# A change to a kernel

A Trainium2 kernel in Tile. Each change is traced through the code before it is run; then its result is given, and at the end why.

## The inputs

The reference program's inputs, by name, type and shape:

~~~text
x: float32 [4096, 512]
adj: int32 [4096, 4096]
L0_gnn_WQ: float32 [512, 512]
L0_gnn_WK: float32 [512, 512]
L0_gnn_WV: float32 [512, 512]
L0_gnn_we: float32 [1, 64]
L0_gnn_be: float32 [1]
L1_gnn_W_self: float32 [512, 512]
L1_gnn_b_self: float32 [512]
L1_gnn_W_nb: float32 [512, 512]
L1_gnn_b_nb: float32 [512]
L1_gnn_W_comb: float32 [1024, 512]
L1_gnn_b_comb: float32 [512]
~~~

## The kernel

This version passes the check below. Parts that the changes do not touch are left out, as marked.

~~~python
from contextlib import ExitStack
import concourse.bass as bass
import concourse.tile as tile
from concourse import mybir
from concourse.bass import ds, ts
from concourse.masks import make_identity
from concourse._compat import with_exitstack
F32 = mybir.dt.float32
BF16 = mybir.dt.bfloat16
I32 = mybir.dt.int32
AF = mybir.ActivationFunctionType
ALU = mybir.AluOpType
AX = mybir.AxisListType
PSUM = bass.MemoryType.PSUM
DRAM = bass.MemoryType.DRAM
P = 128
D = 512
NC = D // P
H = 8
HD = D // H
EPS = 1e-5
NEG = -1.0e30
FLOOR = -1.0e29
TIE = -(2.0**-25)
def layernorm(nc, pool, x, xn, n):
    st = pool.tile([P, n, 6], F32, tag="ln_st", name="ln_st")
    mv = pool.tile([P, n, 2], F32, tag="ln_mv", name="ln_mv")
# ... lines 28 to 30 left out
    v = pool.tile([P, n], F32, tag="ln_v", name="ln_v")
    nc.vector.tensor_scalar(v, mv[:, :, 1], EPS, None, ALU.add)
    s = pool.tile([P, n], F32, tag="ln_s", name="ln_s")
    nc.scalar.activation(s, v, AF.Sqrt)
    r = pool.tile([P, n], F32, tag="ln_r", name="ln_r")
    nc.vector.reciprocal(r, s)
    c = pool.tile([P, n], F32, tag="ln_c", name="ln_c")
# ... lines 38 to 45 left out
def split3(nc, pool, src, d1, d2, d3, shape):
    nc.scalar.copy(d1, src)
    r = pool.tile(shape, F32, tag="split_r", name="split_r")
    nc.vector.tensor_tensor(r, src, d1, ALU.subtract)
    nc.scalar.copy(d2, r)
    nc.vector.tensor_tensor(d3, r, d2, ALU.subtract)
# ... lines 52 to 69 left out
):
    nc = tc.nc
    N = x.shape[0]
    KT = N // P
    TB = 4
    NB = KT // TB
    CH = 512
    NCH = N // CH
    HALF = N // 2
    G8 = 8
    NG = KT // G8
    GPH = NG // 2
    QCH = 1024
    dram = ctx.enter_context(tc.tile_pool(name="dram", bufs=1, space=DRAM))
    qT_d = dram.tile([2, KT, P, 2, P], F32, tag="qT_d", name="qT_d")
    kT_d = dram.tile([2, P, N], F32, tag="kT_d", name="kT_d")
    vS_d = dram.tile([P, KT, 4, 3, HD], BF16, tag="vS_d", name="vS_d")
    mT_d = dram.tile([KT, P, KT, P], BF16, tag="mT_d", name="mT_d")
    x1_d = dram.tile([N, D], F32, tag="x1_d", name="x1_d")
    cpool = ctx.enter_context(tc.tile_pool(name="const", bufs=1))
    ident = cpool.tile([P, P], F32, tag="ident", name="ident")
    make_identity(nc, ident)
    identb = cpool.tile([P, P], BF16, tag="identb", name="identb")
    nc.vector.tensor_copy(identb, ident)
    deg = cpool.tile([P, KT, N // QCH], F32, tag="deg", name="deg")
    with ExitStack() as l0:
        rpool = l0.enter_context(tc.tile_pool(name="resident", bufs=1))
        kT = rpool.tile([P, 2, N], F32, tag="kT", name="kT")
        vS = rpool.tile([P, KT, 4, 3, HD], BF16, tag="vS", name="vS")
        e_all = rpool.tile([P, KT, H], F32, tag="e_all", name="e_all")
        with ExitStack() as pa:
            wp = pa.enter_context(tc.tile_pool(name="w", bufs=1))
            ap = pa.enter_context(tc.tile_pool(name="a", bufs=2))
            pst = pa.enter_context(tc.tile_pool(name="pst", bufs=2, space=PSUM))
            psm = pa.enter_context(tc.tile_pool(name="psm", bufs=4, space=PSUM))
            pse = pa.enter_context(tc.tile_pool(name="pse", bufs=1, space=PSUM))
            def load_x(b):
                xt = ap.tile([P, TB, D], F32, tag="xt", name="xt")
                nc.sync.dma_start(
                    xt, x[ds(b * TB * P, TB * P), :].rearrange("(t p) f -> p t f", p=P)
                )
                return xt
            nxt = load_x(0)
            ws = []
            for name, w in (("wq", wqT), ("wk", wkT), ("wv", wvT)):
                t = wp.tile([P, NC, D], F32, tag=name, name=name)
# ... lines 116 to 118 left out
            web = wp.tile([P, 2], F32, tag="web", name="web")
            nc.gpsimd.memset(web, 0.0)
            for j in range(2):
                nc.gpsimd.dma_start(
                    web[j * HD : (j + 1) * HD, j : j + 1], we.rearrange("o d -> d o")
                )
            beb = wp.tile([P, 1], F32, tag="beb", name="beb")
            nc.gpsimd.dma_start(beb, be.rearrange("(o d) -> o d", o=1).to_broadcast([P, 1]))
            for b in range(NB):
                xt = nxt
                if b + 1 < NB:
                    nxt = load_x(b + 1)
                xn = ap.tile([P, TB, D], F32, tag="xn", name="xn")
                layernorm(nc, ap, xt, xn, TB)
                hT = ap.tile([P, NC, TB * P], F32, tag="hT", name="hT")
                for t in range(TB):
                    pt = pst.tile([P, NC, P], F32, tag="pt", name="pt")
# ... lines 136 to 138 left out
                qst = ap.tile([P, NC, TB * P], F32, tag="qst", name="qst")
                kst = ap.tile([P, 2, TB * P], F32, tag="kst", name="kst")
                for w_s, isq in ((wq_s, True), (wk_s, False)):
                    for e in range(NC):
                        pm = psm.tile([P, TB * P], F32, tag="pm", name="pm")
                        for c in range(NC):
                            nc.tensor.matmul(
                                pm,
                                w_s[:, c, ts(e, P)],
                                hT[:, c, :],
# ... lines 149 to 151 left out
                        if isq:
                            nc.vector.tensor_copy(qst[:, e, :], pm)
                        elif e < 2:
                            nc.vector.tensor_copy(kT[:, e, ts(b, TB * P)], pm)
                        else:
                            nc.scalar.copy(kst[:, e - 2, :], pm)
                for g in range(2):
                    for t in range(TB):
# ... lines 160 to 165 left out
                vst = ap.tile([P, TB, 4, 3, HD], BF16, tag="vst", name="vst")
                for t in range(TB):
                    pm = psm.tile([P, H, HD], F32, tag="pm", name="pv")
                    for c in range(NC):
                        nc.tensor.matmul(
                            pm,
                            hT[:, c, ts(t, P)],
                            wv_s[:, c, :],
# ... lines 174 to 176 left out
                    for g in range(2):
                        dst = vS[:, b * TB + t] if g == 0 else vst[:, t]
                        split3(
                            nc, ap, pm[:, 4 * g : 4 * g + 4, :],
                            dst[:, :, 0, :], dst[:, :, 1, :], dst[:, :, 2, :],
                            [P, 4, HD],
                        )
                    pe = pse.tile([P, H], F32, tag="pe", name="pe")
# ... lines 185 to 196 left out
        with ExitStack() as pb:
            bp = pb.enter_context(tc.tile_pool(name="b", bufs=2))
            b3 = pb.enter_context(tc.tile_pool(name="b3", bufs=3))
            ps_s = pb.enter_context(tc.tile_pool(name="ps_s", bufs=2, space=PSUM))
            ps_t = pb.enter_context(tc.tile_pool(name="ps_t", bufs=2, space=PSUM))
            ps_a = pb.enter_context(tc.tile_pool(name="ps_a", bufs=2, space=PSUM))
            def load_tile(g, qt):
                qT = bp.tile([P, 2, P], F32, tag="qT", name="qT")
                nc.sync.dma_start(qT, qT_d[g, qt])
                xg = bp.tile([P, 2 * P], F32, tag="xg", name="xg")
                nc.sync.dma_start(xg, x[ts(qt, P), ts(g, 2 * P)])
                am = bp.tile([P, N], BF16, tag="am", name="am")
                for j in range(N // QCH):
                    at = b3.tile([P, QCH], I32, tag="adj", name="adj")
# ... lines 211 to 215 left out
            def mask_out(qt, am):
                for j in range(N // QCH):
                    mk = bp.tile([P, QCH], BF16, tag="mk", name="mk")
                    nc.vector.tensor_scalar(
                        mk, am[:, ts(j, QCH)], -1.0, None, ALU.is_ge, ALU.add,
                        accum_out=deg[:, qt, j : j + 1],
                    )
                    pt = ps_t.tile([P, G8, P], BF16, tag="pt", name="ptm")
                    for i in range(G8):
                        nc.tensor.transpose(pt[:, i, :], mk[:, ts(i, P)], identb)
                    mT = bp.tile([P, G8, P], BF16, tag="mT", name="mT")
                    nc.scalar.copy(mT, pt)
                    nc.gpsimd.dma_start(mT_d[qt, :, ts(j, G8), :], mT)
            def compare(u, s, hf):
                S, m = u["S"][s], u["m"][s]
                hd = b3.tile([P, HALF], BF16, tag="hd", name="hd")
                nc.vector.tensor_scalar(
                    hd, S[:, ts(hf, HALF)], m[:, 1:2], TIE, ALU.subtract, ALU.is_ge
                )
                u["hd"][s, hf] = hd
            def scores(u, j):
                g, qt, pr = u["at"]
                for s in range(2):
                    pss = ps_s.tile([P, CH], F32, tag=f"ps{s}", name=f"ps{s}")
                    u["ps"][s] = pss
                    nc.tensor.matmul(
                        pss,
                        u["qT"][s * HD : (s + 1) * HD, pr, :],
                        kT[s * HD : (s + 1) * HD, pr, ts(j, CH)],
                        start=True,
                        stop=True,
                    )
                for s in range(2):
                    h = 4 * g + 2 * pr + s
                    nc.scalar.activation(
# ... lines 251 to 253 left out
                        bias=e_all[:, qt, h : h + 1],
                        scale=HD**-0.5,
                    )
            def rowmax(u, hf):
# ... lines 258 to 269 left out
            def transposed(u, k):
                s, gi = divmod(k, NG)
                hd = u["hd"][s, gi // GPH]
                pt = ps_t.tile([P, G8, P], BF16, tag="pt", name="pt")
# ... lines 274 to 277 left out
                hT = b3.tile([P, G8, P], BF16, tag="hdT", name="hdT")
# ... lines 279 to 283 left out
            def values(u, k, hT):
                g, qt, pr = u["at"]
                s, gi = divmod(k, NG)
                if gi == 0:
                    u["av"] = ps_a.tile([P, 3 * HD], F32, tag="av", name="av")
# ... lines 289 to 297 left out
                if gi == NG - 1:
                    nc.vector.tensor_reduce(
                        u["o"][:, ts(2 * pr + s, HD)],
                        u["av"].rearrange("p (t d) -> p d t", t=3),
                        AX.X,
                        ALU.add,
                    )
                    if pr == 1 and s == 1:
                        xo = bp.tile([P, 2 * P], F32, tag="xo", name="xo")
                        nc.vector.scalar_tensor_tensor(
                            xo, u["o"], 1.0 / H, u["xg"], ALU.mult, ALU.add
                        )
                        nc.gpsimd.dma_start(x1_d[ts(qt, P), ts(g, 2 * P)], xo)
            tiles = [(g, qt) for g in range(2) for qt in range(KT)]
            loaded = load_tile(*tiles[0])
            prev = None
            NK = 2 * NG
            for ti in range(len(tiles) + 1):
                for pr in range(2):
                    u = None
                    if ti < len(tiles):
                        g, qt = tiles[ti]
                        if pr == 0:
                            qT, xg, am = loaded
                            o = bp.tile([P, 2 * P], F32, tag="o", name="o")
                        if g == 1 and qt == 0:
                            nc.sync.dma_start(kT[:, pr, :], kT_d[pr])
                        u = {
                            "at": (g, qt, pr), "qT": qT, "xg": xg, "am": am, "o": o,
                            "S": [b3.tile([P, N], F32, tag="S", name="S") for _ in range(2)],
                            "m": [b3.tile([P, 2], F32, tag=f"m{s}", name=f"m{s}") for s in range(2)],
# ... lines 329 to 364 left out
    with ExitStack() as l1:
        rp = l1.enter_context(tc.tile_pool(name="l1res", bufs=1))
        rdeg = rp.tile([P, KT], F32, tag="rdeg", name="rdeg")
# ... lines 368 to 370 left out
        Gs = rp.tile([P, KT, 3, D], BF16, tag="Gs", name="Gs")
        R = rp.tile([P, KT, D], F32, tag="R", name="R")
        with ExitStack() as pf:
            fp = pf.enter_context(tc.tile_pool(name="fold", bufs=1))
            pst = pf.enter_context(tc.tile_pool(name="pst1", bufs=2, space=PSUM))
            psm = pf.enter_context(tc.tile_pool(name="psm1", bufs=4, space=PSUM))
            wS = fp.tile([P, NC, D], F32, tag="wS", name="wS")
            wN = fp.tile([P, NC, D], F32, tag="wN", name="wN")
            bb = fp.tile([P, D], F32, tag="bb", name="bb")
            nc.sync.dma_start(bb, bcomb.rearrange("(o d) -> o d", o=1).to_broadcast([P, D]))
            with tc.tile_pool(name="foldtmp", bufs=1) as ft:
                for k, (wT, bias, dst) in enumerate(((wselfT, bself, wS), (wnbT, bnb, wN))):
                    wt = ft.tile([P, NC, D], F32, tag="wt", name="wt")
                    nc.sync.dma_start(wt, wT.rearrange("(c p) f -> p c f", p=P))
                    wc = ft.tile([P, NC, D], F32, tag="wc", name="wc")
                    nc.sync.dma_start(wc, wcomb[ts(k, D), :].rearrange("(c p) f -> p c f", p=P))
                    bc = ft.tile([P, NC], F32, tag="bc", name="bc")
                    nc.sync.dma_start(bc, bias.rearrange("(c p) -> p c", p=P))
                    bw = ft.tile([P, NC, P], F32, tag="bw", name="bw")
                    for c in range(NC):
                        nc.vector.tensor_copy(bw[:, c, :], bc[:, c : c + 1].to_broadcast([P, P]))
                    for i in range(NC):
                        pm = psm.tile([P, D], F32, tag="pm", name="pmw")
                        for c in range(NC):
                            nc.tensor.matmul(
                                pm, wt[:, c, ts(i, P)], wc[:, c, :],
                                start=(c == 0), stop=(c == NC - 1),
                            )
                        nc.scalar.copy(dst[:, i, :], pm)
                    pm = psm.tile([P, D], F32, tag="pm", name="pmb")
                    for c in range(NC):
                        nc.tensor.matmul(
                            pm, bw[:, c, :], wc[:, c, :], start=(c == 0), stop=(c == NC - 1)
                        )
                    nc.vector.tensor_tensor(bb, pm, bb, ALU.add)
            fq = pf.enter_context(tc.tile_pool(name="f2", bufs=2))
            for qt in range(KT):
                xt = fq.tile([P, 1, D], F32, tag="xt", name="xt1")
                nc.sync.dma_start(xt[:, 0, :], x1_d[ts(qt, P), :])
                xn = fq.tile([P, 1, D], F32, tag="xn", name="xn1")
                layernorm(nc, fq, xt, xn, 1)
                pt = pst.tile([P, NC, P], F32, tag="pt", name="pt1")
                for c in range(NC):
                    nc.tensor.transpose(pt[:, c, :], xn[:, 0, ts(c, P)], ident)
                hT = fq.tile([P, NC, P], F32, tag="hT", name="hT1")
                nc.scalar.activation(hT, pt, AF.Relu)
                pg = psm.tile([P, D], F32, tag="pm", name="pg")
                pr_ = psm.tile([P, D], F32, tag="pm", name="pr")
# ... lines 419 to 425 left out
        with ExitStack() as pc:
            cp = pc.enter_context(tc.tile_pool(name="c", bufs=3))
            psc = pc.enter_context(tc.tile_pool(name="psc", bufs=2, space=PSUM))
            for qt in range(KT):
                mT = cp.tile([P, KT, P], BF16, tag="mT1", name="mT1")
                nc.sync.dma_start(mT, mT_d[qt])
                x1 = cp.tile([P, D], F32, tag="x1", name="x1")
                nc.sync.dma_start(x1, x1_d[ts(qt, P), :])
                pa_ = psc.tile([P, D], F32, tag="agg", name="agg")
# ... lines 435 to 440 left out
                y = cp.tile([P, D], F32, tag="y", name="y")
# ... lines 442 to 446 left out
SEG = 256
NPL = 4096 // SEG
LIST = 24
LEV = 4
BINS = 32
META = 64
M_PEN = LIST
M_DEG = 2 * LIST
M_LN = M_DEG + 1
M_RD = M_LN + 2
ROW = D + META
M_X = ROW
ROWX = ROW + D
CAPS = (24, 15, 14, 13, 12, 12, 12, 11, 11, 11, 10, 10, 10, 10, 9, 9,
        9, 9, 9, 8, 8, 8, 8, 8, 7, 7, 7, 7, 6, 6, 6, 5)
GRP = 4
GMAX = 10
DENSE = 8
MAGIC = 0x5F3759DF
def stats_of(nc, pool, x, mv):
    st = pool.tile([P, 6], F32, tag="st_s", name="st_s")
    nc.vector.bn_stats(st, x)
    nc.vector.bn_aggr(mv, st)
def newton(nc, pool, v, r, n, steps):
    c = pool.tile([P, n], F32, tag="nw_c", name="nw_c")
    for _ in range(steps):
        nc.vector.tensor_tensor(c, r, r, ALU.mult)
        nc.vector.tensor_tensor(c, c, v, ALU.mult)
        nc.vector.tensor_scalar(c, c, -0.5, 1.5, ALU.mult, ALU.add)
        nc.vector.tensor_tensor(r, r, c, ALU.mult)
# ... lines 477 to 479 left out
):
    nc = tc.nc
    N = x.shape[0]
    KT = N // P
    TB = 2
    NB = KT // TB
    dram = ctx.enter_context(tc.tile_pool(name="sdram", bufs=1, space=DRAM))
    K_d = dram.tile([N + P, ROWX], F32, tag="K_d", name="K_d")
    V_d = dram.tile([N * H, HD], F32, tag="V_d", name="V_d")
    G_d = dram.tile([N + P, D], F32, tag="G_d", name="G_d")
    W_d = dram.tile([N, SEG], F32, tag="W_d", name="W_d")
    X1_d = dram.tile([N, D], F32, tag="X1_d", name="X1_d")
    cp = ctx.enter_context(tc.tile_pool(name="sconst", bufs=1))
    ident = cp.tile([P, P], F32, tag="sid", name="sid")
    make_identity(nc, ident)
    identb = cp.tile([P, P], BF16, tag="sidb", name="sidb")
    beb = cp.tile([P, 1], F32, tag="sbe", name="sbe")
    hio = cp.tile([P, H], F32, tag="hio", name="hio")
    nc.gpsimd.iota(hio, [[1, H]], base=0, channel_multiplier=0, allow_small_or_imprecise_dtypes=True)
    ones = cp.tile([P, P], F32, tag="s1", name="s1")
    nc.vector.memset(ones, 1.0)
    flags = cp.tile([P, KT], F32, tag="flags", name="flags")
    nc.vector.memset(flags, 0.0)
    nfl = [0]
    def flag_col():
        nfl[0] += 1
        return flags[:, nfl[0] - 1 : nfl[0]]
    perm = cp.tile([P, KT], I32, tag="perm", name="perm")
    sidx = cp.tile([P, KT, LIST], I32, tag="sidx", name="sidx")
    smeta = cp.tile([P, KT, 8], F32, tag="smeta", name="smeta")
    cnts = cp.tile([P, KT], F32, tag="cnts", name="cnts")
    bb = cp.tile([P, D], F32, tag="sbb", name="sbb")
    wp = ctx.enter_context(tc.tile_pool(name="sw", bufs=1))
    EARLY_V = list(range(1, KT - 1, 2))
    late_v = [t for t in range(KT) if t not in EARLY_V]
    RING = 3
    room = wp.tile([P, KT * D], F32, tag="hT_R", name="hTall")
    def hT(t):
        k = RING + late_v0.index(t) if t in late_v0 else EARLY_V.index(t) % RING
        return room[:, ts(k, D)].rearrange("p (c q) -> p c q", q=P)
# ... lines 520 to 522 left out
    def load_w(name, w, tag):
        t = wp.tile([P, NC, D], F32, tag=tag, name=name)
        nc.sync.dma_start(t, w.rearrange("(c p) f -> p c f", p=P))
        ws[name] = t
    V_w = V_d.rearrange("(n h) d -> n (h d)", h=H)
    def project(dst, h, w):
        for c in range(NC):
            nc.tensor.matmul(dst, h[:, c, :], w[:, c, :], start=(c == 0), stop=(c == NC - 1))
    with ExitStack() as pa:
        pa.enter_context(tc.manual_schedule())
        lp = pa.enter_context(tc.tile_pool(name="sl", bufs=1))
        li = pa.enter_context(ExitStack())
        ap = li.enter_context(tc.tile_pool(name="sa", bufs=2))
        l3 = pa.enter_context(ExitStack())
        a3 = l3.enter_context(tc.tile_pool(name="sa3", bufs=4))
        pst = pa.enter_context(tc.tile_pool(name="spst", bufs=2, space=PSUM))
        psm = pa.enter_context(tc.tile_pool(name="spsm", bufs=4, space=PSUM))
        psw = pa.enter_context(tc.tile_pool(name="spsw", bufs=2, space=PSUM))
        XB = 4
        st = [dict() for _ in range(KT)]
        def load_x(t):
            xt = ap.tile([P, D], F32, tag="xt", name="xt", bufs=10)
            nc.sync.dma_start(xt, x[ts(t, P), :])
            st[t]["x"] = xt
        def load_adj(t):
            halves = []
            for j in range(2):
                k = (2 * t + j) % 7
                if k < 4:
                    at = a3.tile([P, N // 2], I32, tag="adjt", name="adjt")
                else:
                    at = spare[:, ts(k - 4, N // 2)].bitcast(I32)
                nc.sync.dma_start(at, adj[ts(t, P), ts(j, N // 2)])
                halves.append(at)
            st[t]["adj"] = halves
        def no_self(t):
            j, c = divmod(t * P, N // 2)
            blk = st[t]["adj"][j][:, c : c + P]
            st[t]["own"] = ap.tile([P, P], I32, tag="own", name="own", bufs=3)
            nc.gpsimd.affine_select(
                out=st[t]["own"], in_=blk, pattern=[[1, P]], compare_op=ALU.is_equal, fill=0,
                base=0, channel_multiplier=-1,
            )
            nc.gpsimd.affine_select(
                out=blk, in_=blk, pattern=[[1, P]], compare_op=ALU.not_equal, fill=0,
                base=0, channel_multiplier=-1,
            )
        web = lp.tile([P, HD], F32, tag="swe", name="swe")
        bcs = [cp.tile([P, NC], F32, tag=f"bc{k}", name="bc") for k in range(2)]
        for t in range(XB):
            load_x(t)
        nc.scalar.dma_start(web, we.to_broadcast([P, HD]))
        load_w("wk", wkT, "w_a")
        load_adj(0)
# ... lines 577 to 581 left out
        planes = lp.tile([P, NPL, P], BF16, tag="planes", name="planes")
        for s in range(NPL):
            nc.vector.tensor_scalar(planes[:, s, :], ident, float(2 ** (s + 8)), None, ALU.mult)
        meta = lp.tile([P, KT, META], F32, tag="meta", name="meta")
        nc.gpsimd.memset(meta, 0.0)
        jrow = lp.tile([P, SEG], BF16, tag="jrow", name="jrow")
        nc.gpsimd.iota(jrow, [[1, SEG]], base=0, channel_multiplier=0, allow_small_or_imprecise_dtypes=True)
        sgb = lp.tile([P, 1], F32, tag="sgb", name="sgb")
# ... lines 590 to 593 left out
        zero = lp.tile([P, D], F32, tag="s0", name="s0")
        nc.gpsimd.memset(zero, 0.0)
        top = lp.tile([P, KT, LIST], F32, tag="top", name="top")
        degs = lp.tile([P, KT, 2], F32, tag="degs", name="degs")
        selfs = lp.tile([P, KT], F32, tag="selfs", name="selfs")
        slot0 = lp.tile([P, KT], F32, tag="slot0", name="slot0")
        tri = lp.tile([P, P], BF16, tag="tri", name="tri")
        onesb = lp.tile([P, P], BF16, tag="onesb", name="onesb")
        binv = lp.tile([P, BINS, KT], F32, tag="binv", name="binv")
        pio = lp.tile([P, P], F32, tag="pio", name="pio")
        pcol = lp.tile([P, 1], F32, tag="pcol", name="pcol")
        def pads():
            for c in range(0, ROWX, D):
                w = min(D, ROWX - c)
                nc.gpsimd.dma_start(K_d[N : N + P, c : c + w], zero[:, 0:w])
            nc.gpsimd.dma_start(G_d[N : N + P, :], zero)
# ... lines 610 to 630 left out
        def masks(t, j):
            mk = ap.tile([P, N // 2], BF16, tag="mkt", name="mkt", bufs=4)
            nc.scalar.activation(
                mk, st[t]["adj"][j], AF.Sigmoid, bias=sgb, scale=400.0,
                accum_out=degs[:, t, j : j + 1],
            )
            st[t].setdefault("mk", []).append(mk)
        def of_self(t):
            junk = ap.tile([P, P], BF16, tag="junk", name="junk", bufs=1)
            nc.scalar.activation(
                junk, st[t]["own"], AF.Sigmoid, bias=sgb, scale=400.0,
                accum_out=selfs[:, t : t + 1],
            )
        def pack(t):
            pw = psw.tile([P, SEG], F32, tag="pw", name="pw")
            nc.tensor.matmul(pw, identb, jrow, start=True, stop=False)
            for s in range(NPL):
                j, i = divmod(s, NPL // 2)
                nc.tensor.matmul(
                    pw, planes[:, s, :], st[t]["mk"][j][:, ts(i, SEG)],
                    start=False, stop=(s == NPL - 1),
                )
            st[t]["pw"] = pw
        def stats(t):
            if t % XB == 0:
                mvs = ap.tile([P, XB, 2], F32, tag="mv", name="mv", bufs=3)
                for k in range(XB):
                    st[t + k]["mv"] = mvs
            stats_of(nc, ap, st[t]["x"], st[t]["mv"][:, t % XB, :])
        def deviations(t):
            mv = st[t]["mv"]
            v = ap.tile([P, XB], F32, tag="rs_v", name="rs_v")
            nc.vector.tensor_scalar(v, mv[:, :, 1], EPS, None, ALU.add)
            g = ap.tile([P, XB], I32, tag="rs_h", name="rs_h")
            nc.vector.tensor_scalar(g, v.bitcast(I32), 1, None, ALU.logical_shift_right)
            rs = meta[:, t : t + XB, M_LN]
            nc.vector.tensor_scalar(rs.bitcast(I32), g, -1.0, float(MAGIC), ALU.mult, ALU.add)
            newton(nc, ap, v, rs, XB, 3)
            nc.vector.scalar_tensor_tensor(
                meta[:, t : t + XB, M_LN + 1], mv[:, :, 0], -1.0, rs, ALU.mult, ALU.mult
            )
        def norm(t):
            hn = ap.tile([P, D], F32, tag="hn", name="hn")
            nc.scalar.activation(
                hn, st[t]["x"], AF.Relu, bias=meta[:, t, M_LN + 1 : M_LN + 2],
                scale=meta[:, t, M_LN : M_LN + 1],
            )
            st[t]["hn"] = hn
        def turned(t):
            pt = pst.tile([P, NC, P], F32, tag="pt", name="pt")
            for c in range(NC):
                nc.tensor.transpose(pt[:, c, :], st[t]["hn"][:, ts(c, P)], ident)
            st[t]["pt"] = pt
        def turned_copy(t):
            nc.scalar.copy(hT(t), st[t]["pt"])
        def keys(t):
            st[t]["pk"] = psm.tile([P, D], F32, tag="pm", name="pk")
            project(st[t]["pk"], hT(t), ws["wk"])
        def keys_out(t):
            ks = ap.tile([P, D], F32, tag="ks", name="ks")
            nc.vector.scalar_tensor_tensor(
                ks.rearrange("p (h d) -> p h d", h=H),
                st[t]["pk"].rearrange("p (h d) -> p h d", h=H), HD**-0.5,
                web.unsqueeze(1).to_broadcast([P, H, HD]), ALU.mult, ALU.add,
            )
            nc.gpsimd.dma_start(K_d[ts(t, P), 0:D], ks)
        def values(t, ps):
            pv = ps.tile([P, D], F32, tag="pm", name="pv")
            project(pv, hT(t), ws["wv"])
            return pv
        def values_out(t, pv, pool, eng):
            vs = pool.tile([P, D], F32, tag="gs", name="vs")
            nc.scalar.activation(vs, pv, AF.Copy, scale=1.0 / H)
            eng.dma_start(V_w[ts(t, P), :], vs)
        def words_out(t):
            ww = ap.tile([P, SEG], F32, tag="ww", name="ww")
            nc.scalar.copy(ww, st[t]["pw"])
            nc.gpsimd.dma_start(W_d[ts(t, P), :], ww)
        def top24(dst, src, w1, w2):
            nc.vector.max(dst[:, 0:8], src)
            nc.vector.match_replace(w1, dst[:, 0:8], src, 0.0)
            nc.vector.max(dst[:, 8:16], w1)
            nc.vector.match_replace(w2, dst[:, 8:16], w1, 0.0)
            nc.vector.max(dst[:, 16:24], w2)
        def words_top(t):
            w1 = ap.tile([P, SEG], F32, tag="w1", name="w1", bufs=1)
            w2 = ap.tile([P, SEG], F32, tag="w2", name="w2", bufs=1)
            top24(top[:, t, :], st[t]["pw"], w1, w2)
        BATCHES = (0, 8, 16, 24, 28, 30, KT)
        NBM = 8
        def decode(t0, n):
            W = n * LIST
            src = top[:, t0 : t0 + n, :].rearrange("p t l -> p (t l)")
            nc.vector.tensor_reduce(flag_col(), top[:, t0 : t0 + n, LIST - 1], AX.X, ALU.max)
            wi = lp.tile([P, NBM * LIST], I32, tag="d_wi", name="d_wi")[:, :W]
            nc.vector.tensor_copy(wi, src)
            ji = lp.tile([P, NBM * LIST], I32, tag="d_ji", name="d_ji")[:, :W]
            nc.vector.tensor_scalar(ji, wi, SEG - 1, None, ALU.bitwise_and)
            jf = lp.tile([P, NBM * LIST], F32, tag="d_jf", name="d_jf")[:, :W]
            nc.vector.tensor_scalar(jf, ji, float(1 - 127 * SEG), None, ALU.add)
            nc.vector.tensor_scalar(wi, wi, 8, None, ALU.logical_shift_right)
            wf = lp.tile([P, NBM * LIST], F32, tag="d_wf", name="d_wf")[:, :W]
            nc.vector.tensor_copy(wf, wi)
            cand = lp.tile([P, NBM, LEV, LIST], F32, tag="d_cand", name="d_cand")[:, :n]
            pb = lp.tile([P, NBM * LIST], I32, tag="d_pb", name="d_pb")[:, :W]
            yield
            for l in range(LEV):
                nc.vector.tensor_scalar(pb, wf.bitcast(I32), 0x7F800000, None, ALU.bitwise_and)
                nc.vector.scalar_tensor_tensor(
                    cand[:, :, l, :], pb.rearrange("p (t l) -> p t l", l=LIST),
# ... lines 741 to 750 left out
            lf = lp.tile([P, NBM, LIST], F32, tag="d_lf", name="d_lf")[:, :n]
            w1 = lp.tile([P, LEV * LIST], F32, tag="d_w1", name="d_w1")
            w2 = lp.tile([P, LEV * LIST], F32, tag="d_w2", name="d_w2")
# ... lines 754 to 764 left out
            z = lp.tile([P, NBM, LIST], F32, tag="d_z", name="d_z")[:, :n]
# ... lines 766 to 780 left out
            pen = mt[:, :, M_PEN : M_PEN + LIST]
            nc.gpsimd.tensor_scalar(pen, mt[:, :, 0:LIST], float(N), NEG, ALU.is_ge, ALU.mult)
            nc.gpsimd.tensor_scalar(pen, pen, beb, None, ALU.add)
            nc.gpsimd.dma_start(
                K_d[ds(t0 * P, n * P), D:ROW].rearrange("(t p) f -> p t f", p=P), mt
            )
        def on(step, t, *args):
            if 0 <= t < KT:
                step(t, *args)
# ... lines 790 to 797 left out
        def decode_some(n):
            for _ in range(n):
                next(decoding, None)
        FROM_X = KT // 2
        for t in range(KT):
# ... lines 803 to 806 left out
            if t == 3:
                nc.scalar.dma_start(beb, be.rearrange("(o d) -> o d", o=1).to_broadcast([P, 1]))
            on(no_self, t + 1)
            on(masks, t, 0)
# ... lines 811 to 820 left out
            if t in EARLY_V:
                st[t]["pv"] = values(t, psm)
            on(turned, t + 1)
            if t == 1:
# ... lines 825 to 839 left out
        for b in range(4):
# ... lines 841 to 843 left out
            )
        nc.sync.dma_start(bb, bcomb.rearrange("(o d) -> o d", o=1).to_broadcast([P, D]))
        for b, bias in zip(bcs, (bself, bnb)):
            nc.sync.dma_start(b, bias.rearrange("(c p) -> p c", p=P))
        l3.close()
        fo = pa.enter_context(tc.tile_pool(name="sfo", bufs=3))
        def more_values(n):
            for t in late_v[:n]:
                values_out(t, values(t, psm), fo, nc.scalar)
            del late_v[:n]
        rk = pa.enter_context(tc.tile_pool(name="srk", bufs=1))
        one = rk.tile([P, BINS * KT], F32, tag="r_one", name="r_one")
        nc.gpsimd.memset(one, 1.0)
        degc = rk.tile([P, KT], F32, tag="degc", name="degc")
        nc.vector.tensor_tensor(degc, degs[:, :, 0], degs[:, :, 1], ALU.add)
        rank = rk.tile([P, KT], I32, tag="rank", name="rank")
        nc.vector.tensor_scalar(rank, degc, float(BINS - 1), None, ALU.min)
        nc.vector.tensor_copy(degc, rank)
        oh = rk.tile([P, BINS, KT], BF16, tag="r_oh", name="r_oh")
        nc.vector.tensor_tensor(
            oh, degc.unsqueeze(1).to_broadcast([P, BINS, KT]), binv, ALU.is_equal
        )
        tot = rk.tile([P, BINS * KT], F32, tag="r_tot", name="r_tot")
        acc = rk.tile([P, BINS * KT], F32, tag="r_acc", name="r_acc")
        ohf = oh.rearrange("p b t -> p (b t)")
        HF = BINS * KT // 2
        pts = [psm.tile([P, HF], F32, tag="pm", name="r_pt") for k in range(2)]
# ... lines 871 to 873 left out
        pps = [psm.tile([P, HF], F32, tag="pm", name="r_pp") for k in range(2)]
# ... lines 875 to 893 left out
        ri = rk.tile([P, 2, KT], I32, tag="r_i", name="r_i")
        nc.vector.tensor_scalar(ri[:, 0, :], rank, P - 1, None, ALU.bitwise_and)
        nc.vector.tensor_scalar(ri[:, 1, :], rank, 7, None, ALU.logical_shift_right)
        rf = rk.tile([P, 2, KT], F32, tag="r_f", name="r_f")
        nc.vector.tensor_copy(rf, ri)
        ohp = rk.tile([P, KT, P], BF16, tag="r_ohp", name="r_ohp")
        HK = 27
        for t in range(HK, KT):
            nc.gpsimd.tensor_scalar(ohp[:, t, :], pio, rf[:, 0, t : t + 1], None, ALU.is_equal)
        ohr = rk.tile([P, KT, KT], F32, tag="r_tot", name="r_ohr")
        nc.vector.tensor_tensor(
            ohr, rf[:, 1, :].unsqueeze(2).to_broadcast([P, KT, KT]),
            pio[:, 0:KT].unsqueeze(1).to_broadcast([P, KT, KT]), ALU.is_equal,
        )
        nc.vector.tensor_tensor(
            ohp[:, 0:HK, :], rf[:, 0, 0:HK].unsqueeze(2).to_broadcast([P, HK, P]),
            pio.unsqueeze(1).to_broadcast([P, HK, P]), ALU.is_equal,
        )
        tk = rk.tile([P, KT, 2, KT], BF16, tag="r_acc", name="r_tk")
        nc.scalar.activation(tk[:, :, 0, :], ohr, AF.Copy, scale=pcol)
        nc.vector.tensor_tensor(
            tk[:, :, 1, :], ohr, pio[:, 0:KT].unsqueeze(2).to_broadcast([P, KT, KT]), ALU.mult
        )
        pp = psm.tile([P, 2, KT], F32, tag="pm", name="r_pm")
# ... lines 918 to 926 left out
        p0 = rk.tile([P, KT], F32, tag="r_p0", name="r_p0")
        nc.vector.tensor_copy(p0, pp[:, 0, :])
        nc.vector.scalar_tensor_tensor(perm, pp[:, 1, :], float(P), p0, ALU.mult, ALU.add)
    with ExitStack() as pb:
        gp = pb.enter_context(tc.tile_pool(name="sg", bufs=4))
        bp = pb.enter_context(tc.tile_pool(name="sb", bufs=2))
        xp = pb.enter_context(tc.tile_pool(name="sbx", bufs=8))
        psq = pb.enter_context(tc.tile_pool(name="spsq", bufs=2, space=PSUM))
        pst = pb.enter_context(tc.tile_pool(name="spst2", bufs=2, space=PSUM))
        psm = pb.enter_context(tc.tile_pool(name="spsm2", bufs=4, space=PSUM))
        pb.enter_context(tc.manual_schedule())
        def gather(dst, src, idx):
            last[0] = nc.gpsimd.indirect_dma_start(
                out=dst, out_offset=None, in_=src,
                in_offset=bass.IndirectOffsetOnAxis(ap=idx, axis=0),
            )
        def put_rows(dst, r, src):
            if puts and puts[-1] is last[0]:
                nc.gpsimd.memset(gap, 0.0)
            new = nc.gpsimd.indirect_dma_start(
                out=dst, out_offset=bass.IndirectOffsetOnAxis(ap=perm[:, r : r + 1], axis=0),
                in_=src, in_offset=None,
            )
            for old in puts:
                tc.declare_no_dep(new.ins, old.ins, reason="disjoint rows")
            puts.append(new)
            last[0] = new
        puts, last = [], [None]
        gap = cp.tile([P, 1], F32, tag="gap", name="gap")
        def transposed(src):
            pt = pst.tile([P, NC, P], F32, tag="tr", name="tr")
            for c in range(NC):
                nc.tensor.transpose(pt[:, c, :], src[:, ts(c, P)], ident)
            return pt
        st = [dict() for _ in range(KT)]
        def rows(r):
            km = xp.tile([P, ROWX], F32, tag="km", name="km", bufs=8)
            gather(km, K_d[:, :], perm[:, r : r + 1])
            st[r].update(km=km, xg=km[:, M_X:ROWX])
        def lists(r):
            nc.vector.tensor_copy(sidx[:, r, :], st[r]["km"][:, D : D + LIST])
        def query_norm(r):
            s = st[r]
            nc.scalar.copy(smeta[:, r, :], s["km"][:, D + M_DEG : D + M_DEG + 8])
            s["hq"] = bp.tile([P, D], F32, tag="hn", name="hq")
            nc.scalar.activation(
                s["hq"], s["xg"], AF.Relu, bias=smeta[:, r, M_LN + 1 - M_DEG : M_LN + 2 - M_DEG],
                scale=smeta[:, r, M_LN - M_DEG : M_LN + 1 - M_DEG],
            )
        def query_turn(r):
            st[r]["hqp"] = transposed(st[r]["hq"])
        def query_copy(r):
            s = st[r]
            s["hqT"] = bp.tile([P, NC, P], F32, tag="hqT", name="hqT")
            nc.scalar.copy(s["hqT"], s["hqp"])
        def query(r):
            s = st[r]
            s["q"] = psq.tile([P, D], F32, tag="q", name="q")
            project(s["q"], s["hqT"], ws["wq"])
        def key_gathers(r):
            S = CAPS[r]
            tiles = [(st[r]["km"][:, 0:D].unsqueeze(1), 0, 1)]
            todo = []
            for g0 in range(1, S, GRP):
                g = min(GRP, S - g0)
                kg = gp.tile([P, GRP, D], F32, tag="kg", name="kg")
                for i in range(g):
                    todo.append((kg[:, i, :], K_d[:, :], sidx[:, r, g0 + i : g0 + i + 1]))
                tiles.append((kg[:, :g, :], g0, g))
            st[r]["kg"] = tiles
            return todo
        def value_gathers(r):
            s = st[r]
            s["o"] = xp.tile([P, D], F32, tag="o", name="o", bufs=2)
            return [(s["o"][:, ts(h, HD)], V_d[:, :], s["vi"][:, h : h + 1]) for h in range(H)]
        def scores(r):
            s = st[r]
            sc = bp.tile([P, LIST, H], F32, tag="sc", name="sc")
            for kk, g0, g in s["kg"]:
                pr = bp.tile([P, GRP, D], F32, tag="pr", name="pr", bufs=1)
                nc.vector.tensor_tensor(
                    pr[:, :g, :], s["q"].unsqueeze(1).to_broadcast([P, g, D]), kk, ALU.mult
                )
                nc.vector.tensor_reduce(
                    sc[:, g0 : g0 + g, :],
                    pr[:, :g, :].rearrange("p g (h d) -> p g h d", h=H), AX.X, ALU.add,
                )
            s["sc"] = sc
        def winners(r):
            s = st[r]
            S = CAPS[r]
            sc = s["sc"]
            idf = s["km"][:, D : D + LIST]
            pen = s["km"][:, D + M_PEN : D + M_PEN + LIST]
            nc.vector.tensor_tensor(
                sc[:, :S, :], sc[:, :S, :], pen[:, :S].unsqueeze(2).to_broadcast([P, S, H]),
                ALU.add,
            )
            m = bp.tile([P, H], F32, tag="m", name="m")
            nc.vector.tensor_reduce(
                m, sc[:, :S, :].rearrange("p s h -> p h s"), AX.X, ALU.max
            )
            nc.vector.tensor_tensor(
                sc[:, :S, :], sc[:, :S, :], m.unsqueeze(1).to_broadcast([P, S, H]), ALU.subtract
            )
            scf = sc[:, :S, :].rearrange("p s h -> p (s h)")
            nc.vector.tensor_scalar(scf, scf, TIE, None, ALU.is_ge)
            nc.vector.tensor_reduce(cnts[:, r : r + 1], scf, AX.X, ALU.add)
            nc.vector.tensor_tensor(
                sc[:, :S, :], sc[:, :S, :], idf[:, :S].unsqueeze(2).to_broadcast([P, S, H]),
                ALU.mult,
            )
            win = bp.tile([P, H], F32, tag="win", name="win")
            nc.vector.tensor_reduce(
                win, sc[:, :S, :].rearrange("p s h -> p h s"), AX.X, ALU.add
            )
            nc.vector.tensor_scalar(win, win, float(N - 1), float(H), ALU.min, ALU.mult)
            vi = xp.tile([P, H], I32, tag="vi", name="vi")
            nc.vector.tensor_tensor(vi, win, hio, ALU.add)
            s["vi"] = vi
        def layer1_stats(r):
            s = st[r]
            xo = xp.tile([P, D], F32, tag="xo", name="xo", bufs=2)
            nc.vector.tensor_tensor(xo, s["xg"], s["o"], ALU.add)
            nc.sync.dma_start(X1_d[ts(r, P), :], xo)
            mv = bp.tile([P, 2], F32, tag="mv1", name="mv1")
            stats_of(nc, bp, xo, mv)
            v = bp.tile([P, 1], F32, tag="v1", name="v1")
            nc.vector.tensor_scalar(v, mv[:, 1:2], EPS, None, ALU.add)
            rs = bp.tile([P, 1], F32, tag="rs1", name="rs1")
            nc.scalar.activation(rs, v, AF.Sqrt)
            s.update(xo=xo, mv=mv, v=v, rs=rs)
        def layer1_norm(r):
            s = st[r]
            xo, mv, v, rs = (s[k] for k in ("xo", "mv", "v", "rs"))
            nc.vector.reciprocal(rs, rs)
            newton(nc, bp, v, rs, 1, 1)
            nb = bp.tile([P, 1], F32, tag="nb1", name="nb1")
            nc.vector.scalar_tensor_tensor(nb, mv[:, 0:1], -1.0, rs, ALU.mult, ALU.mult)
            hn = bp.tile([P, D], F32, tag="hn1", name="hn1")
            nc.scalar.activation(hn, xo, AF.Relu, bias=nb, scale=rs)
            s["hn"] = hn
        def layer1_turn(r):
            st[r]["hnp"] = transposed(st[r]["hn"])
        def layer1_copy(r):
            s = st[r]
            s["hT1"] = bp.tile([P, NC, P], F32, tag="hT1", name="hT1")
            nc.scalar.copy(s["hT1"], s["hnp"])
        def layer1(r):
            s = st[r]
            for k, w in (("pg", wN), ("pr", wS)):
                s[k] = psm.tile([P, D], F32, tag="pm", name=k)
                project(s[k], s["hT1"], w)
        def layer1_move(r):
            s = st[r]
            s["gs"] = bp.tile([P, D], F32, tag="gs", name="gs")
            nc.scalar.copy(s["gs"], s["pg"])
        def layer1_out(r):
            s = st[r]
            own = bp.tile([P, D], F32, tag="own", name="own", bufs=1)
            nc.vector.scalar_tensor_tensor(
                own, s["pg"], smeta[:, r, M_RD + 1 - M_DEG : M_RD + 2 - M_DEG], bb,
                ALU.mult, ALU.add,
            )
            nc.vector.tensor_tensor(R[:, r, :], s["pr"], own, ALU.add)
        def scatter(r):
            put_rows(G_d[:, :], r, st[r]["gs"])
            st[r] = None
        F = None
        def load_fold():
            F = wp.tile([P, 4 * NC + 2, D], F32, tag="hT_R", name="sF")
            for k, wT in enumerate((wselfT, wnbT)):
                nc.sync.dma_start(
                    F[:, ds(2 * k * NC, NC), :], wT.rearrange("(c p) f -> p c f", p=P)
                )
                nc.sync.dma_start(
                    F[:, ds((2 * k + 1) * NC, NC), :],
                    wcomb[ts(k, D), :].rearrange("(c p) f -> p c f", p=P),
                )
                for c in range(NC):
                    nc.vector.tensor_copy(
                        F[:, 4 * NC + k, ts(c, P)], bcs[k][:, c : c + 1].to_broadcast([P, P])
                    )
            return F
        folded = [None, None]
        def fold(k):
            folded[k] = []
            wc = F[:, ds((2 * k + 1) * NC, NC), :]
            for i in range(NC):
                pm = psm.tile([P, D], F32, tag="pm", name="pmw")
                project(pm, F[:, ds(2 * k * NC, NC), ts(i, P)], wc)
                folded[k].append(pm)
        def fold_copy(k):
            for i, pm in enumerate(folded[k]):
                nc.scalar.copy((wS, wN)[k][:, i, :], pm)
            folded[k] = psm.tile([P, D], F32, tag="pm", name="pmb")
            project(
                folded[k], F[:, 4 * NC + k, :].rearrange("p (c q) -> p c q", q=P),
                F[:, ds((2 * k + 1) * NC, NC), :],
            )
        def fold_bias(k):
            nc.vector.tensor_tensor(bb, folded[k], bb, ALU.add)
        between = {
            2: [(fold, 0)], 3: [(fold_copy, 0)], 4: [(fold_bias, 0), (fold, 1)],
            5: [(fold_copy, 1)], 6: [(fold_bias, 1)],
        }
        def dense_words():
            wg = bp.tile([P, DENSE, SEG], F32, tag="pr", name="wg", bufs=1)
            for r in range(DENSE):
                gather(wg[:, r, :], W_d[:, :], perm[:, r : r + 1])
            return wg
        def dense_turn(wg):
            wT = wp.tile([P, 2, DENSE, P], I32, tag="w_a", name="wT")
            for a in range(0, DENSE, 2):
                pt = pst.tile([P, NC, P], F32, tag="tr", name="tr")
                for h in range(2):
                    for b in range(2):
                        nc.tensor.transpose(pt[:, 2 * h + b, :], wg[:, a + b, ts(h, P)], ident)
                nc.vector.tensor_copy(
                    wT[:, :, a : a + 2, :], pt.rearrange("p (h b) q -> p h b q", h=2)
                )
            return wT
        def on(step, r):
            if 0 <= r < KT:
                return step(r)
            return []
        LAST = {
# ... lines 1154 to 1156 left out
            "copy": {KT - 3: KT + 1, KT - 2: KT + 2, KT - 1: KT + 3},
            "layer1": {
                KT - 5: KT, KT - 4: KT + 1, KT - 3: KT + 2, KT - 2: KT + 2, KT - 1: KT + 3
            },
            "move": {
                KT - 5: KT + 1, KT - 4: KT + 2, KT - 3: KT + 3, KT - 2: KT + 3, KT - 1: KT + 4
            },
        }
        def late(step, kind, i, lag):
            out_ = []
            for r in range(KT):
                if LAST[kind].get(r, r + lag) == i:
                    out_ += step(r) or []
            return out_
        for i in range(-5, KT + 5):
            if i == 1:
                F = load_fold()
            if i == 3:
                wS = wp.tile([P, NC, D], F32, tag="w_b", name="swS")
                wN = bp.tile([P, NC, D], F32, tag="swN", name="swN", bufs=1)
            if i == 7:
                R = wp.tile([P, KT, D], F32, tag="hT_R", name="sR")
            if i == KT:
                late(layer1_stats, "stats", i, 3)
            a, b = on(key_gathers, i), late(value_gathers, "value", i, 2)
            while a or b:
                for q, n in ((a, max(1, round(len(a) / max(1, len(b))))), (b, 1)):
                    for g in q[:n]:
                        gather(*g)
                    del q[:n]
            on(rows, i + 5)
            on(query_copy, i + 2)
            late(layer1_copy, "copy", i, 5)
            late(layer1_move, "move", i, 7)
            if i >= KT:
                late(layer1_out, "move", i, 7)
            if i != KT:
                late(layer1_stats, "stats", i, 3)
            on(query_norm, i + 4)
            on(query, i + 1)
            late(layer1, "layer1", i, 6)
            if i == KT + 3:
                wT = dense_turn(wg)
            if i in (-1, 0):
                n = 5 if i < 0 else KT
                for t in late_v[:n]:
                    values_out(t, values(t, psm), bp, nc.sync)
                del late_v[:n]
            for step, k in between.get(i, ()):
                step(k)
            on(scores, i)
            if i < KT:
                late(layer1_out, "move", i, 7)
            late(scatter, "move", i, 7)
            if i == KT + 1:
                wg = dense_words()
            on(winners, i)
            late(layer1_norm, "stats", i, 3)
            on(query_turn, i + 3)
            late(layer1_turn, "turn", i, 4)
            on(lists, i + 4)
    fl = ExitStack()
    fp = fl.enter_context(tc.tile_pool(name="sfl", bufs=1))
    over = fp.tile([P, KT], F32, tag="over", name="over")
    r = 0
    while r < KT:
        e = r
        while e < KT and CAPS[e] == CAPS[r]:
            e += 1
        nc.vector.tensor_scalar(
            over[:, r:e], smeta[:, r:e, 0], float(CAPS[r] - 1), 256.0, ALU.is_gt, ALU.mult
        )
        r = e
    nc.vector.tensor_scalar(cnts, cnts, float(H), 256.0, ALU.not_equal, ALU.mult)
    nc.vector.tensor_tensor(over, over, cnts, ALU.max)
    nc.vector.tensor_tensor(over, over, flags, ALU.max)
    with tc.tile_pool(name="spsf", bufs=1, space=PSUM) as psf:
        fm = fp.tile([P, 1], F32, tag="fm", name="fm")
        nc.vector.tensor_reduce(fm, over, AX.X, ALU.max)
        nc.vector.tensor_scalar(fm, fm, 256.0, None, ALU.is_ge)
        fps = psf.tile([1, 1], F32, tag="fp", name="fp")
        nc.tensor.matmul(fps, fm, ones[:, 0:1], start=True, stop=True)
        fi = cp.tile([1, 1], I32, tag="fi", name="fi")
        nc.vector.tensor_copy(fi, fps)
    fl.close()
    with ExitStack() as pd:
        dp = pd.enter_context(tc.tile_pool(name="sd", bufs=4))
        gp = pd.enter_context(tc.tile_pool(name="sdg", bufs=3))
        psd = pd.enter_context(tc.tile_pool(name="spsd", bufs=1, space=PSUM))
        order = pd.enter_context(ExitStack())
        order.enter_context(tc.manual_schedule())
        dacc = [psd.tile([P, D], F32, tag=f"da{r}", name="da") for r in range(DENSE)]
        masks, keys = {}, {}
        def dense_mask(s):
            mk = gp.tile([P, 2, DENSE, P], F32, tag="mk", name="mk")
            nc.vector.tensor_scalar(
                mk.rearrange("p h b q -> p (h b q)").bitcast(I32),
                wT.rearrange("p h b q -> p (h b q)"), 22 - s, 0x40000000,
                ALU.logical_shift_left, ALU.bitwise_and,
            )
            masks[s] = mk
        def dense_keys(s):
            gk = gp.tile([P, 2, D], F32, tag="gk", name="gk")
            nc.scalar.dma_start(
                gk, G_d[ds(s * SEG, SEG), :].rearrange("(h p) f -> p h f", p=P)
            )
            keys[s] = gk
        def dense_sum(s):
            todo = [(h, r) for h in range(2) for r in range(DENSE)]
            if s == NPL - 1:
                todo.sort(key=lambda hr: hr[1])
            for h, r in todo:
                nc.tensor.matmul(
                    dacc[r], masks[s][:, h, r, :], keys[s][:, h, :],
                    start=(s == 0 and h == 0), stop=(s == NPL - 1 and h == 1),
                )
        def load_x1(r):
            x1 = dp.tile([P, D], F32, tag="x1", name="x1", bufs=9)
            nc.sync.dma_start(x1, X1_d[ts(r, P), :])
            return x1
        def finish(r, acc, by, x1):
            y = R[:, r, :]
            nc.vector.scalar_tensor_tensor(y, acc, by, y, ALU.mult, ALU.add)
            nc.vector.scalar_tensor_tensor(y, y, 0.0, x1, ALU.max, ALU.add)
            done.append((r, y))
        def put():
            put_rows(out[:, :], *done.pop(0))
        def total(g, n):
            acc = dp.tile([P, D], F32, tag="acc", name="acc", bufs=2)
            nc.vector.tensor_reduce(
                acc, g[:, 0:n, :].rearrange("p n f -> p f n"), AX.X, ALU.add
            )
            return acc
        def halved(g, n):
            while n > 1:
                h = n // 2
                nc.vector.tensor_tensor(
                    g[:, 0:h, :], g[:, 0:h, :], g[:, n - h : n, :], ALU.add
                )
                n -= h
            return g[:, 0, :]
        half = cp.tile([P, DENSE], F32, tag="half", name="half")
        nc.vector.tensor_scalar(half, smeta[:, 0:DENSE, M_RD - M_DEG], 0.5, None, ALU.mult)
        done = []
        puts.clear()
        for s in range(NPL):
            dense_keys(s)
        ahead = 3
        for s in range(ahead):
            dense_mask(s)
            dense_sum(s)
        s = ahead
        calls = 0
        pace = 11
        x1s = {}
        for r in range(DENSE, KT):
            n = CAPS[r] - 1
            for q in [*range(r, min(r + 4, KT)), *(range(DENSE) if r == KT - 1 else ())]:
                if q not in x1s:
                    x1s[q] = load_x1(q)
            gg = gp.tile([P, GMAX, D], F32, tag="gg", name="gg", bufs=3)
# ... lines 1318 to 1335 left out
def kernel_body(tc, *args):
    left = sparse_path(tc, *args)
    with tc.If(left > 0):
        general_path(tc, *args)
def program(arrays):
    import concourse.bacc as _bacc
    nc = _bacc.Bacc("TRN2", target_bir_lowering=False, num_devices=1)
    args = [
        nc.dram_tensor(n, a.shape, mybir.dt.from_np(a.dtype), kind="ExternalInput").ap()
        for n, a in arrays.items()
    ]
    args.append(
        nc.dram_tensor("out_dram", arrays["x_dram"].shape, F32, kind="ExternalOutput").ap()
    )
    with tile.TileContext(nc) as tc:
        kernel_body(tc, *args)
    return nc
def layout(inputs):
    import numpy as np
    names = [
        ("x", False), ("adj", False), ("L0_gnn_WQ", True), ("L0_gnn_WK", True),
        ("L0_gnn_WV", True), ("L0_gnn_we", False), ("L0_gnn_be", False),
        ("L1_gnn_W_self", True), ("L1_gnn_b_self", False), ("L1_gnn_W_nb", True),
        ("L1_gnn_b_nb", False), ("L1_gnn_W_comb", False), ("L1_gnn_b_comb", False),
    ]
    return {
        f"{n}_dram": np.ascontiguousarray(np.asarray(inputs[n]).T if t else np.asarray(inputs[n]))
        for n, t in names
    }
def kernel(**inputs):
    from concourse.bass_utils import run_bass_kernel_spmd as _run
    arrays = layout(inputs)
    r = _run(program(arrays), [arrays], core_ids=[0])
    return r.results[0]["out_dram"]
~~~

## The check

Each version is built for the chip and then run in the instruction-level simulator with its race detector on. The run must end, and the outputs must be finite and agree with the reference within bounds. A version can fail by a data race, a semaphore race, a deadlock, NaN or inf, wrong values, a read of memory that it has not written, or a refusal by the build. The simulator fills memory that was never written with NaN and refuses most reads of bytes that still belong to an earlier tile. Tile gives a tile its slot at its first write; tiles of one tag take their slots in the order in which the code first writes them, while other ready work may be reordered; a deadlock over slots is found when the kernel is built.

## Change 1, to the kernel above

~~~diff
--- before.py
+++ after.py
@@ -1048,6 +1048,9 @@
             s = st[r]
             xo = xp.tile([P, D], F32, tag="xo", name="xo", bufs=2)
             nc.vector.tensor_tensor(xo, s["xg"], s["o"], ALU.add)
+            pm_ = psm.tile([P, D], F32, tag="pm", name="pmk")
+            nc.vector.tensor_scalar(pm_[:, 0:8], s["sc"][:, 0, :], TIE, None, ALU.is_ge)
+            nc.vector.copy_predicated(xo.rearrange("p (h d) -> p h d", h=H), pm_[:, 0:8].bitcast(I32).unsqueeze(2).to_broadcast([P, H, HD]), s["o"].rearrange("p (h d) -> p h d", h=H))
             nc.sync.dma_start(X1_d[ts(r, P), :], xo)
             mv = bp.tile([P, 2], F32, tag="mv1", name="mv1")
             stats_of(nc, bp, xo, mv)
~~~

### Trace

1. The single hunk, in `layer1_stats(r)`, adds a tile `pm_` to PSUM pool `psm`, tag `pm` (bufs=4, shape [P, D] F32, 2 KiB, one bank). A Vector `tensor_scalar` writes `pm_[:, 0:8]` from `s["sc"][:, 0, :]`. A Vector `copy_predicated` overwrites `xo` with `s["o"]` where the mask is nonzero. No semaphore, DRAM shape or pool size changes.

2. Are the operands legal? The PSUM write is F32, a 4-byte dtype, and the PSUM page of the Trainium skill allows that for VectorE. The mask is the only PSUM tensor input of the second instruction; `s["o"]` and `xo` are SBUF tiles starting at partition 0. Mask view [P, 8, 64], destination [P, 8, 64] and data [P, 8, 64] agree. The bitcast keeps 4 bytes. Banks: `psq` 2, `pst` 2, `psm` 4, which is 8 as before. Nothing printed makes this a refusal.

3. Do the names exist? `scores(r)` runs at i = r and ends with `s["sc"] = sc`. `late(layer1_stats, "stats", i, 3)` runs r at i = r + 3 by default, and `st[r] = None` comes only in `scatter`, with lag 7. The key is present, and slot 0 of `sc` is written because `tiles` starts with `(…, 0, 1)`. No unwritten read arises from the name.

4. Does the `sc` slot live that long? The tile is `bp.tile([P, LIST, H], F32, tag="sc", name="sc")`, and `bp` has bufs=2. Before the change its last reader was `winners(r)`, in iteration r. Now the last reader is at r + 3.
   - i=0: `scores(0)` takes slot 0.
   - i=1: `scores(1)` takes slot 1.
   - i=2: `scores(2)` first writes the third tile, by its Vector `tensor_reduce` into `sc[:, g0 : g0 + g, :]`. It needs slot 0, which is released only after every accessor of `sc(0)`.
   - i=3: `layer1_stats(0)` reads `sc(0)` on Vector.
   The write that wants the slot therefore stands ahead of the read that frees it, on the same engine.

5. Could the read be moved ahead of that write? The block has `pb.enter_context(tc.manual_schedule())`, so each engine should follow written order. A comparison helps: `key_gathers(0)` has S = 24, giving 6 `kg` tiles over 4 slots, all written in code ahead of `scores(0)`, which reads them. That works because the gathers are on GpSimd and the reads on Vector, so the two queues advance separately. Here writer and reader share the Vector queue, which the PSUM page calls strict FIFO. `scores(2)` waits for an instruction behind it. The cycle repeats for middle trips: `sc(12)` wants the slot of `sc(10)`, read at i=13. The rows of `LAST["stats"]` are left out, but they concern the end and cannot undo r = 0.

6. Does the new `pm` tile also meet a full pool? At i=2, `fold(0)` writes four `pmw` tiles, filling all four slots. Their readers are the `nc.scalar.copy((wS, wN)[k][:, i, :], pm)` lines of `fold_copy(0)`, at i=3 after `layer1_stats(0)`. In `layer1_stats(0)` the Vector write of `pm_` waits for one of these copies. The following Vector lines produce `v`, and ScalarE's `nc.scalar.activation(rs, v, AF.Sqrt)` needs `v`. That Sqrt precedes `fold_copy(0)` in ScalarE's order. So Vector waits for the copy, the copy stands behind Sqrt, and Sqrt waits for Vector. This is a second, independent cycle across two strict FIFO queues. It does not rest on the `sc` tag.

7. What values would result if the order could be met? `winners(r)` rewrites `sc` in place: a 0/1 comparison, then a multiplication by `idf`. At the new read each entry is 0 or a nonnegative id. Both are at least TIE = -2^-25, so the mask is 1.0 everywhere, and its bits are nonzero. `xo` would become `s["o"]` alone, with the residual `xg` lost in `X1_d` and in the layer 1 input. This is a finite wrong value, but it lies behind the stalls.

8. Is there a race on `xo`? The add, `copy_predicated`, the store and `bn_stats` all touch one Tile tile, and their dependencies are tracked. The store follows the predicated write in the code. That suspicion closes with `nc.sync.dma_start(X1_d[ts(r, P), :], xo)`, placed after the new lines.

9. Weighing: the `sc` slot cycle at i=2 is met first and is certain under the fixed order. The `pm` cycle at i=3 would follow on its own, and the lost residual would show only if both were absent. The forecast is a deadlock over slots found while the kernel is built.

Verdict before the run: it deadlocks (chance of passing: 2 in 100).

### Result

The version deadlocked.

~~~text
DeadlockException: Deadlock detected!
Tile kg_3537 (needed by I-3543, InstDMACopy from kernel.py::939) is waiting for a slot of tag 'kg' (without tag= or offset=, a tile's tag is its name) of pool 'sg' (bufs=4); all of that tag's slots are held by kg_3399, kg_3400, kg_3401, kg_3402.
Tile sc_3501 (needed by I-3504, InstTensorReduce from kernel.py::1010) is waiting for a slot of tag 'sc' (without tag= or offset=, a tile's tag is its name) of pool 'sb' (bufs=2); all of that tag's slots are held by sc_3252, sc_3365.
Tile q_3624 (needed by I-3625, InstMatmult from kernel.py::530) is waiting for a slot of tag 'q' (without tag= or offset=, a tile's tag is its name) of pool 'spsq' (bufs=2); all of that tag's slots are held by q_3360, q_3476.
If the tiles on a line above must be live at the same time, raise bufs= for their tag or give some of them another tag.
  line 1371, in kernel: r = _run(program(arrays), [arrays], core_ids=[0])
  line 1353, in program: with tile.TileContext(nc) as tc:
~~~

## Why change 1 failed

Another version passed the same check. Against the failing version:

~~~diff
--- before.py
+++ after.py
@@ -1048,9 +1048,6 @@
             s = st[r]
             xo = xp.tile([P, D], F32, tag="xo", name="xo", bufs=2)
             nc.vector.tensor_tensor(xo, s["xg"], s["o"], ALU.add)
-            pm_ = psm.tile([P, D], F32, tag="pm", name="pmk")
-            nc.vector.tensor_scalar(pm_[:, 0:8], s["sc"][:, 0, :], TIE, None, ALU.is_ge)
-            nc.vector.copy_predicated(xo.rearrange("p (h d) -> p h d", h=H), pm_[:, 0:8].bitcast(I32).unsqueeze(2).to_broadcast([P, H, HD]), s["o"].rearrange("p (h d) -> p h d", h=H))
             nc.sync.dma_start(X1_d[ts(r, P), :], xo)
             mv = bp.tile([P, 2], F32, tag="mv1", name="mv1")
             stats_of(nc, bp, xo, mv)
@@ -1237,6 +1234,13 @@
         fm = fp.tile([P, 1], F32, tag="fm", name="fm")
         nc.vector.tensor_reduce(fm, over, AX.X, ALU.max)
         nc.vector.tensor_scalar(fm, fm, 256.0, None, ALU.is_ge)
+        pm_ = psf.tile([P, 2, H], F32, tag="pmk", name="pmk", bufs=1)
+        nc.vector.tensor_scalar(pm_[:, 1, :], cnts[:, 0:8], TIE, None, ALU.is_ge)
+        zo = fp.tile([P, D], F32, tag="zo", name="zo")
+        zi = fp.tile([P, D], F32, tag="zi", name="zi")
+        nc.vector.memset(zo, 1.0)
+        nc.vector.memset(zi, 1.0)
+        nc.vector.copy_predicated(zo.rearrange("p (h d) -> p h d", h=H), pm_[:, 1, :].bitcast(I32).unsqueeze(2).to_broadcast([P, H, HD]), zi.rearrange("p (h d) -> p h d", h=H))
         fps = psf.tile([1, 1], F32, tag="fp", name="fp")
         nc.tensor.matmul(fps, fm, ones[:, 0:1], start=True, stop=True)
         fi = cp.tile([1, 1], I32, tag="fi", name="fi")
~~~

The new `tensor_scalar` in `layer1_stats(r)` reads `s["sc"][:, 0, :]`. Tag `sc` in pool `sb` has `bufs=2`, and before the change its last accessor was `winners(r)`, in trip i = r. With `late(layer1_stats, "stats", i, 3)` the last reader of `sc(0)` moves to i = 3.

`scores(0)` and `scores(1)` take both slots. At i = 2 the first `tensor_reduce` of `scores(2)` needs one. Both it and the read that would release it are Vector instructions, and `tc.manual_schedule()` keeps the written order, so the write waits for an instruction behind it. The message reports this: `sc_3501`, needed by I-3504, an InstTensorReduce, with the slots held by `sc_3252` and `sc_3365`.

The other two lines likely follow from it. `scores(2)` never finishes reading its own four `kg` tiles (CAPS 14 gives 13 gathered rows in groups of 4, 4, 4, 1), so `kg_3537` of r = 3 waits. Nor does it release its `q`, so `q_3624`, likely of r = 4, waits.

The deciding rule, that a slot comes free only after the tile's last access, is the checker's and shows in the message; the fixed order comes from the code. The first hunk cures the fault by removing the late read.

On a chip. The build stops while the instructions are being ordered, so no program exists and nothing reaches a chip.

The trace in hindsight. Steps 4 and 5 decided it: they found the `sc` cycle at i = 2, and the message names that tag, pool and reduce. Recounted: six `kg` tiles for S = 24, and eight PSUM banks.

The `pm` cycle of step 6 follows from the printed orders of Vector and ScalarE, but the message does not list it, since Vector stops one trip earlier; not run. The passing version does not have it, because `pm_` is gone from `psm`. The lost residual of step 7 is not run either, and its "nonnegative id" leans on `decode`, which is partly left out. The passing version lacks that fault too. Step 5 handled the left-out rows of `LAST` openly.

To carry over. When a change adds a read of an older tile in a software-pipelined loop under `tc.manual_schedule()`, compare the trips between the tile's first write and its new last read with its tag's `bufs`, and see whether the next writer of the slot stands ahead of that read on the same engine.
